# A change to a kernel

A Trainium2 kernel in raw Bass. Each change is traced through the code before it is run; then its result is given, and at the end why.

## The inputs

From the reference program:

~~~python
kernel_name = 'mk_macaron_d1_jaxref_r4_acb5e0'
_drawn_inputs = setup_inputs
def setup_inputs(seed: int=0):
    np.random.seed(seed)
    _w = jnp.asarray
    def _L0_attn_setup():
        import jax, jax.numpy as jnp
        import numpy as np
        B, S, D, H = (2, 512, 256, 16)
        DK = D // H
        NEG = -65504.0
        key = jax.random.key(seed)
        ks = jax.random.split(key, 5)
        scale = 1.0 / np.sqrt(D)
        return {'x': jax.random.normal(ks[0], (B, S, D), dtype=jnp.float32), 'W_q': jax.random.normal(ks[1], (D, D), dtype=jnp.float32) * scale, 'W_k': jax.random.normal(ks[2], (D, D), dtype=jnp.float32) * scale, 'W_v': jax.random.normal(ks[3], (D, D), dtype=jnp.float32) * scale, 'W_o': jax.random.normal(ks[4], (D, D), dtype=jnp.float32) * scale}
    _L0_attn_in = _L0_attn_setup()
    def _L0_ffn_setup():
        import jax, jax.numpy as jnp
        import numpy as np
        B, S, D = (4, 1024, 256)
        H = 1024
        RH = 256
        E = 16
        K = 2
        NS = 1
        def _swiglu(x, w1, w2, w3):
            return jax.nn.silu(x @ w1) * (x @ w2) @ w3
        key = jax.random.key(seed)
        ks = jax.random.split(key, 9)
        s = 0.02
        return {'x': jax.random.normal(ks[0], (B, S, D), dtype=jnp.float32), 'router_w': jax.random.normal(ks[1], (D, E), dtype=jnp.float32) * s, 'expert_bias': jnp.zeros((E,), dtype=jnp.float32), 'shared_w1': jax.random.normal(ks[2], (NS, D, H), dtype=jnp.float32) * s, 'shared_w2': jax.random.normal(ks[3], (NS, D, H), dtype=jnp.float32) * s, 'shared_w3': jax.random.normal(ks[4], (NS, H, D), dtype=jnp.float32) * s, 'routed_w1': jax.random.normal(ks[5], (E, D, RH), dtype=jnp.float32) * s, 'routed_w2': jax.random.normal(ks[6], (E, D, RH), dtype=jnp.float32) * s, 'routed_w3': jax.random.normal(ks[7], (E, RH, D), dtype=jnp.float32) * s}
    _L0_ffn_in = _L0_ffn_setup()
    _d = {'L0_attn_x': _L0_attn_in['x'], 'L0_attn_W_q': _L0_attn_in['W_q'], 'L0_attn_W_k': _L0_attn_in['W_k'], 'L0_attn_W_v': _L0_attn_in['W_v'], 'L0_attn_W_o': _L0_attn_in['W_o'], 'L0_ffn_router_w': _L0_ffn_in['router_w'], 'L0_ffn_expert_bias': _L0_ffn_in['expert_bias'], 'L0_ffn_shared_w1': _L0_ffn_in['shared_w1'], 'L0_ffn_shared_w2': _L0_ffn_in['shared_w2'], 'L0_ffn_shared_w3': _L0_ffn_in['shared_w3'], 'L0_ffn_routed_w1': _L0_ffn_in['routed_w1'], 'L0_ffn_routed_w2': _L0_ffn_in['routed_w2'], 'L0_ffn_routed_w3': _L0_ffn_in['routed_w3']}
    _x0 = _d['L0_attn_x']
    _d['L0_attn_x'] = jax.random.normal(jax.random.fold_in(jax.random.key(seed), 1), (8, 512, 256), dtype=_x0.dtype)
    del _x0
    return _d
def setup_inputs(seed=0):
    import zlib
    import numpy as np
    out = dict(_drawn_inputs(seed))
    spreads = {'L0_ffn_expert_bias': (0.0, 0.54)}
    factors = {'L0_ffn_router_w': 5.86,
     'L0_ffn_routed_w1': 4.339,
     'L0_ffn_routed_w2': 4.295,
     'L0_ffn_routed_w3': 4.292}
    for name, (base, spread) in spreads.items():
        noise = np.random.default_rng([zlib.crc32(name.encode()), seed]).standard_normal(out[name].shape)
        drawn = base * np.exp(spread * noise) if base else spread * noise
        out[name] = jnp.asarray(drawn.astype(out[name].dtype))
    for name, factor in factors.items():
        out[name] = (out[name] * factor).astype(out[name].dtype)
    return out
~~~

## The kernel

This version passes the check below. Parts that the changes do not touch are left out, as marked.

~~~python
import math
from contextlib import ExitStack
import concourse.bass as bass
from concourse import mybir
P = 128
F32 = mybir.dt.float32
F32R = mybir.dt.float32r
BF16 = mybir.dt.bfloat16
I32 = mybir.dt.int32
U32 = mybir.dt.uint32
ALU = mybir.AluOpType
ACT = mybir.ActivationFunctionType
AX = mybir.AxisListType
CT = 4
CHUNK = CT * P
EPS = 1e-5
TOPK = 2
class Shapes:
    def __init__(self, x, router_w, shared_w1, routed_w1):
        self.B, self.S, self.D = x.shape
        self.T = self.B * self.S
        self.NT = self.T // P
        self.NC = self.T // CHUNK
        self.KD = self.D // P
        self.E = router_w.shape[1]
        self.RH = routed_w1.shape[2]
        self.KR = self.RH // P
        self.SH = shared_w1.shape[-1]
        self.JS = self.SH // P
        most = (self.T * TOPK + self.E * (P - 1)) // P
        self.NB = -(-most // 4) * 4
        assert self.S == CHUNK and self.D % P == 0 and self.RH == self.D
class Mem:
    def __init__(self, nc, ctx, tag=""):
        self.nc, self.ctx, self.tag = nc, ctx, tag
    def sb(self, name, shape, dt=F32):
        return self.ctx.enter_context(self.nc.sbuf_tensor(self.tag + name, shape, dt))
    def ps(self, name, shape, dt=F32):
        return self.ctx.enter_context(self.nc.psum_tensor(self.tag + name, shape, dt))
    def sem(self, name):
        return self.nc.alloc_semaphore(self.tag + name)
    def sems(self, name, n):
        return [self.sem(f"{name}{i}") for i in range(n)]
def setup(nc, z, g, dram):
    with ExitStack() as ctx:
# ... lines 46 to 49 left out
        KD, E = z.KD, z.E
        @block.gpsimd
        def _(pool):
            n = [0]
            def done(ins):
                n[0] += 1
                ins.then_inc(made, 1)
                pool.wait_ge(made, n[0])
            done(nc.gpsimd.memset(g.ident[:], 0.0))
            done(nc.gpsimd.affine_select(out=g.ident[:], in_=g.ident[:], compare_op=ALU.not_equal, fill=1.0,
                                         base=0, pattern=[[-1, P]], channel_multiplier=1))
            done(nc.gpsimd.memset(g.before[:], 1.0))
            done(nc.gpsimd.affine_select(out=g.before[:], in_=g.before[:], compare_op=ALU.is_gt, fill=0.0,
                                         base=0, pattern=[[1, P]], channel_multiplier=-1))
            done(nc.gpsimd.memset(g.ones[:], 1.0))
            done(nc.gpsimd.memset(g.zero[:], 0.0))
# ... lines 66 to 74 stand in the diff
        def _(sp):
            n = 0
            def load(dst, src):
                nonlocal n
                sp.dma_start(dst, src).then_inc(loaded, 16)
                n += 16
            load(g.rw[:], dram.router_w.rearrange("(k p) e -> p k e", p=P))
            load(g.bias[:], dram.expert_bias.rearrange("(o e) -> o e", o=1).to_broadcast([P, E]))
            sp.wait_ge(loaded, n)
def norm_first(nc, z, g, dram, x_src):
    with ExitStack() as ctx:
        m = Mem(nc, ctx, "nf_")
        x = m.sb("x", [P, z.NT * z.D])
# ... lines 88 to 95 left out
        x_in = m.sems("x_in", 2)
# ... lines 97 to 105 left out
        xn_out = m.sems("xn_out", 2)
        block = ctx.enter_context(nc.Block())
        @block.sync
        def _(sp):
            def load(c, u):
                sp.dma_start(x[:, bass.ds(c * (CT * z.D), CT * z.D)].rearrange("p (t d) -> p t d", d=z.D),
                             x_src[bass.ds(c * CHUNK, CHUNK), :].rearrange("(t p) d -> p t d", p=P)
                             ).then_inc(x_in[u], 16)
            def store(c, c2, u, more):
                sp.wait_ge(normed, c + 1)
                sp.sem_inc(g.held, 1)
                sp.dma_start(dram.xn[bass.ds(c * CHUNK, CHUNK), :].rearrange("(t p) d -> p t d", p=P), xn[:, u]
                             ).then_inc(xn_out[u], 16)
                if more:
                    sp.wait_ge(x_in[u], c2 * 16 + 32)
                    sp.sem_inc(g.held, 1)
                    load(c + 4, u)
                sp.wait_ge(xnT_in, c + 1)
                sp.sem_inc(g.held, 1)
                sp.dma_start(dram.xnT[:, :, bass.ds(c * CHUNK, CHUNK)], xnT[:, u]).then_inc(xn_out[u], 16)
# ... lines 126 to 130 left out
            with sp.Fori(0, z.NC // 2 - 2) as c2:
                for u in range(2):
                    store(c2 * 2 + u, c2, u, True)
            for c in range(z.NC - 4, z.NC):
                store(c, c // 2, c % 2, False)
            for u in range(2):
                sp.wait_ge(xn_out[u], 32 * (z.NC // 2))
        @block.vector
        def _(dve):
            def tile(c, t):
                return x[:, bass.ds(c * (CT * z.D) + t * z.D, z.D)]
            def moments(c, c2, u):
# ... lines 143 to 146 left out
                dve.sem_inc(g.held, 1)
# ... lines 148 to 150 left out
            def normalize(c, c2, u, first):
# ... lines 152 to 154 left out
                for t in range(CT):
                    ins = nc.vector.tensor_scalar(xn[:, u, t, :], tile(c, t), mv[:, u, t, 0:1],
                                                  rstd[:, u, t:t + 1], ALU.subtract, ALU.mult)
                ins.then_inc(normed, 1)
            def logits(c):
                dve.wait_ge(logit, c + 1)
                nc.vector.tensor_copy(g.logits[:, bass.ds(c * (CT * z.E), CT * z.E)],
                                      psL[:, 0:CT * z.E]).then_inc(logit_in, 1)
# ... lines 163 to 170 left out
            with dve.Fori(1, z.NC // 2 - 1) as c2:
                for u in range(2):
                    chunk(c2 * 2 + u, c2, u, False)
            chunk(z.NC - 2, z.NC // 2 - 1, 0, False)
            normalize(z.NC - 1, z.NC // 2 - 1, 1, False)
            logits(z.NC - 3)
            logits(z.NC - 2)
            logits(z.NC - 1)
        @block.gpsimd
        def _(pool):
            with pool.Fori(0, z.NC // 2) as c2:
                for u in range(2):
                    c = c2 * 2 + u
                    pool.wait_ge(var, c + 1)
                    nc.gpsimd.tensor_tensor(veps[:, u, :], mv[:, u, :, 1], g.eps[:, 0:CT], ALU.add).then_inc(eps_in, 1)
# ... lines 186 to 188 left out
        def _(pe):
# ... lines 190 to 198 left out
            def route(c, u, first):
# ... lines 200 to 202 left out
                for t in range(CT):
                    for k in range(z.KD):
                        ins = pe.matmul(psL[:, t * z.E:(t + 1) * z.E], xnT[:, u, k, t * P:(t + 1) * P],
# ... lines 206 to 210 left out
            with pe.Fori(1, z.NC // 2) as c2:
# ... lines 212 to 214 left out
            route(z.NC - 1, 1, False)
        @block.scalar
        def _(act):
# ... lines 218 to 225 left out
            with act.Fori(1, z.NC // 2) as c2:
                for u in range(2):
                    chunk(c2 * 2 + u, c2, u, False)
def feed_forward(nc, z, g, dram, tag, x_src, fill, out):
    KD, KR, E, NT, RH = z.KD, z.KR, z.E, z.NT, z.RH
    TE = NT * E
    NB, NC = z.NB, z.NC
    BEHIND = NC - 3
    with ExitStack() as ctx:
        m = Mem(nc, ctx, tag)
        ew12 = m.sb("ew12", [P, E, KD, 2 * RH])
        ew3 = m.sb("ew3", [P, E, KR, z.D])
        ewf = ew12[:].rearrange("p e k n -> p (e k n)")
        used = [0]
        def early(shape):
            at, n = used[0], math.prod(shape)
            used[0] += n
            axes = dict(zip("abc", shape))
            names = " ".join(axes)
            return ewf[:, at:at + n].rearrange(f"p ({names}) -> p {names}", **axes)
        raw12 = early([KD, 2, z.SH])
        raw3 = early([z.JS, z.D])
        sw12 = m.sb("sw12", [P, 2, KD, 2, z.SH], F32R)
        sw3 = m.sb("sw3", [P, 2, z.JS, z.D], F32R)
# ... lines 250 to 255 left out
        score, sel, tmp, one1, one2 = (early([NT, E]) for _ in range(5))
        count, upto = early([E, NT]), early([E, NT])
        both = m.sb("both", [P, NT, E], BF16)
        top = m.sb("top", [P, 6, NT])
        small = m.sb("small", [P, 8, E])
        small_i = m.sb("small_i", [P, 2, E], I32)
# ... lines 262 to 269 stand in the diff
        yr = xq[:, 0:2].rearrange("p u t d -> p (u t) d")
        assert used[0] <= E * KD * 2 * RH and KD * CHUNK == 4 * z.D and CHUNK == 2 * RH
        GS = 4
        GW = CT * TOPK * z.D
        yg = ewf[:, 0:GS * GW].rearrange("p (s t k d) -> p s t k d", s=GS, t=CT, k=TOPK)
        acc = ewf[:, GS * GW:GS * GW + 2 * CT * z.D].rearrange("p (u t d) -> p u t d", u=2, t=CT)
        xb0 = GS * GW + 2 * CT * z.D
        xb = ewf[:, xb0:xb0 + (NC - BEHIND) * CT * z.D].rearrange("p (u t d) -> p u t d", u=NC - BEHIND, t=CT)
# ... lines 278 to 280 left out
        psR, psC = bank[6], bank[7]
        rUp, rTx, rTh, rY = bank[0:2], bank[2], bank[3], bank[4:6]
        sw_in = m.sems("sw_in", 6)
# ... lines 284 to 290 left out
        xr_ld = m.sems("xr_ld", 2)
        sh_st = m.sems("sh_st", 2)
# ... lines 293 to 305 left out
        sh_done = m.sem("sh_done")
        xb_ld = m.sems("xb_ld", NC - BEHIND)
        xq_ld = m.sems("xq_ld", 4)
        scat = m.sems("scat", 4)
        all_scat = m.sem("all_scat")
        xs_ld = m.sems("xs_ld", 4)
# ... lines 312 to 314 left out
        rs_done = m.sem("rs_done")
        rh_done = m.sem("rh_done")
        th_done = m.sem("th_done")
        hT_ev = m.sem("hT_ev")
        dn_done = m.sem("dn_done")
# ... lines 320 to 331 stand in the diff
            assert (NB // 4 - 2) % 3 == 0
            with eng.Fori(0, (NB // 4 - 2) // 3) as turn:
                for part in range(3):
                    for r in range(4):
                        body(turn * 3 + (part + 1), r, lambda lag: True)
            for n in range(NB - 4, LAST + 1):
                body(n // 4, n % 4, lambda lag, n=n: 0 <= n - lag < NB)
        def chunks_before(eng, body):
            for c in range(BEHIND):
                body(c, c // 2, c % 2, c == 0, False)
        def chunks_behind(eng, body):
            for c in range(BEHIND, NC):
                body(c, c // 2, c % 2, c == BEHIND, c == NC - 1)
        HALF = z.SH // 2
        cols = [(w, h) for h in range(2) for w in range(2)]
        PIECES = ([(raw12[:, :, w, h * HALF:(h + 1) * HALF], sw12[:, :, :, w, h * HALF:(h + 1) * HALF])
                   for w, h in cols]
                  + [(raw3[:, h * (z.JS // 2):(h + 1) * (z.JS // 2)], sw3[:, :, h * (z.JS // 2):(h + 1) * (z.JS // 2)])
                     for h in range(2)])
        @block.sync
        def _(sp):
            def load_x(c):
                sp.dma_start(rawx[:], dram.xnT[:, :, bass.ds(c * CHUNK, CHUNK)]).then_inc(rawx_ld, 16)
            def load_res(c, u):
                sp.dma_start(xr[:, u], x_src[bass.ds(c * CHUNK, CHUNK), :].rearrange("(t p) d -> p t d", p=P)
                             ).then_inc(xr_ld[u], 16)
            def store(c, u):
                sp.wait_ge(sh_done, c * 4 + 8)
                sp.sem_inc(g.held, 1)
                sp.dma_start(dram.sh[bass.ds(c * CHUNK, CHUNK), :].rearrange("(t p) d -> p t d", p=P), xr[:, u]
                             ).then_inc(sh_st[u], 16)
            load_x(0)
            wsrc = [w.rearrange("(k p) n -> p k n", p=P) for w in (dram.shared_w1, dram.shared_w2, dram.shared_w3)]
            for i, (w, h) in enumerate(cols):
                sp.dma_start(PIECES[i][0], wsrc[w][:, :, h * HALF:(h + 1) * HALF]).then_inc(sw_in[i], 16)
            for h in range(2):
                sp.dma_start(PIECES[4 + h][0], wsrc[2][:, h * (z.JS // 2):(h + 1) * (z.JS // 2), :]
# ... lines 369 to 373 left out
            PER = E // (BEHIND - 1)
            assert PER * (BEHIND - 1) == E
            def load_expert(e):
                for dst, src in ((ew12[:, e, :, 0:RH], dram.routed_w1), (ew12[:, e, :, RH:], dram.routed_w2),
                                 (ew3[:, e], dram.routed_w3)):
                    sp.dma_start(dst, src[e].rearrange("(k p) n -> p k n", p=P)).then_inc(ew_in, 16)
            def fetch(q, r):
# ... lines 381 to 390 stand in the diff
                if c == 2:
# ... lines 392 to 397 stand in the diff
                    sp.wait_ge(sh_st[c % 2], c // 2 * 16)
                    load_res(c, c % 2)
            sp.wait_ge(x_lo, BEHIND + 1)
            sp.wait_ge(all_scat, 1)
            for r in range(4):
                fetch(0, r)
            store(BEHIND - 1, (BEHIND - 1) % 2)
# ... lines 405 to 413 stand in the diff
                sp.dma_start(xb[:, i], x_src[bass.ds((BEHIND + i) * CHUNK, CHUNK), :].rearrange("(t p) d -> p t d", p=P)
                             ).then_inc(xb_ld[i], 16)
            for u in range(2):
                sp.wait_ge(sh_st[u], 16 * ((BEHIND + 1 - u) // 2))
            def load_acc(c, u):
                sp.dma_start(acc[:, u], dram.sh[bass.ds(c * CHUNK, CHUNK), :].rearrange("(t p) d -> p t d", p=P)
                             ).then_inc(acc_ld[u], 16)
# ... lines 421 to 442 stand in the diff
        def _(pool):
            for i, (raw, parts) in enumerate(PIECES[2:]):
                pool.wait_ge(w_hi, i + 3)
                nc.gpsimd.tensor_tensor(parts[:, 1], raw, parts[:, 0], ALU.subtract).then_inc(w_lo, 1)
            HT = CT // 2
            NH = NT // HT
            def load(h):
                pool.dma_start(xq[:, h % 4], dram.xn[bass.ds(h * HT * P, HT * P), :].rearrange("(t p) d -> p t d", p=P)
                               ).then_inc(xq_ld[h % 4], 16)
            def send(h):
                pool.wait_ge(xq_ld[h % 4], 16 * (h // 4 + 1))
                pool.sem_inc(g.held, 1)
                for t in range(HT):
                    for k in range(TOPK):
                        at = TOPK * (h * HT + t) + k
                        nc.gpsimd.indirect_dma_start(
                            dram.xs, bass.IndirectOffsetOnAxis(ap=g.slot[:, at:at + 1], axis=0),
                            xq[:, h % 4, t, :], None).then_inc(scat[h % 4], 16)
            per = 16 * HT * TOPK
            for h in range(4):
                load(h)
            if fill:
                for b0 in range(0, NB, 8):
                    pool.dma_start(dram.xs[b0 * P:(b0 + 8) * P, :].rearrange("(b p) d -> p b d", p=P),
                                   g.zero[:].rearrange("p (o d) -> p o d", o=1).to_broadcast([P, 8, z.D])
                                   ).then_inc(g.filled, 16)
                pool.wait_ge(g.filled, 16 * (NB // 8))
                pool.sem_inc(g.held, 1)
            pool.wait_ge(placed, 1)
            pool.sem_inc(g.held, 1)
            for h in range(NH):
                send(h)
                if h >= 1 and h + 3 < NH:
                    pool.wait_ge(scat[(h - 1) % 4], per * ((h - 1) // 4 + 1))
                    load(h + 3)
# ... lines 478 to 502 stand in the diff
                act.wait_ge(rawx_ld, c * 16 + 16)
                nc.scalar.copy(xparts[:, u, 0], rawx[:]).then_inc(x_hi, 1)
            nc.scalar.activation(score.rearrange("p t e -> p (t e)"), g.logits[:], ACT.Sigmoid).then_inc(scored, 1)
            split_x(0, 0)
            for i, (raw, parts) in enumerate(PIECES):
                act.wait_ge(sw_in[i], 16)
                nc.scalar.copy(parts[:, 0], raw).then_inc(w_hi, 1)
            def chunk(c, c2, u, fresh, last):
                for j in range(z.JS):
                    n = c * z.JS + j
# ... lines 513 to 519 left out
            act.sem_inc(xT_ev, 1)
            def step(q, r, has):
                i = q * 4 + r
                if has(0):
                    act.wait_ge(rup_done, i + 3)
                    nc.scalar.activation(silr[:, r % 2, :], rUp[r % 2][:, 0:RH], ACT.Silu).then_inc(rs_done, 1)
# ... lines 526 to 535 left out
        def _(dve):
            dve.sem_inc(h_done, 2)
            dve.sem_inc(sh_done, 4)
            n = [0]
            def link(ins):
                n[0] += 1
                ins.then_inc(rt, 1)
                dve.wait_ge(rt, n[0])
            v = nc.vector
            over_t = lambda a: a.rearrange("p (o e) -> p o e", o=1).to_broadcast([P, NT, E])
            over_e = lambda a: a.rearrange("p (t o) -> p t o", o=1).to_broadcast([P, NT, E])
# ... lines 547 to 549 left out
            def largest(k):
                link(v.tensor_reduce(top[:, k, :], sel, AX.X, ALU.max))
                link(v.tensor_tensor(tmp, sel, over_e(top[:, k, :]), ALU.is_equal))
            def first_of(k, one):
                link(v.tensor_tensor(tmp, tmp, over_t(g.rev[:]), ALU.mult))
                link(v.tensor_reduce(top[:, 2 + k, :], tmp, AX.X, ALU.max))
                link(v.tensor_tensor(one, over_t(g.rev[:]), over_e(top[:, 2 + k, :]), ALU.is_equal))
            def biased():
                dve.wait_ge(scored, 1)
                link(v.tensor_tensor(sel, score, over_t(g.bias[:]), ALU.add))
                largest(0)
            def without_first():
                link(v.scalar_tensor_tensor(sel, one1, -3.0e38, sel, ALU.mult, ALU.add))
                largest(1)
            def second():
                first_of(1, one2)
                link(v.tensor_tensor(both[:], one1, one2, ALU.add))
                dve.sem_inc(picked, 1)
            def gates(k, one):
                link(v.tensor_tensor(tmp, score, one, ALU.mult))
                link(v.tensor_reduce(top[:, 4 + k, :], tmp, AX.X, ALU.add))
                link(v.tensor_scalar(g.gate[:, :, k], top[:, 4 + k, :], 0.5, None, ALU.mult))
            def tile_counts():
                dve.wait_ge(ranked, 1)
                link(v.tensor_copy(count, psC[:, :].rearrange("p (t e) -> p e t", e=E)))
                link(v.tensor_tensor_scan(upto.rearrange("p e t -> p (e t)"), g.keep[:].rearrange("p e t -> p (e t)"),
                                          count.rearrange("p e t -> p (e t)"), 0.0, ALU.mult, ALU.add))
            def expert_blocks():
                link(v.tensor_scalar(small[:, 0, :], upto[:, :, NT - 1], float(P - 1), None, ALU.add))
                link(v.tensor_copy(small_i[:, 0, :], small[:, 0, :]))
                link(v.tensor_single_scalar(small_i[:, 1, :], small_i[:, 0, :], int(math.log2(P)),
                                            ALU.logical_shift_right))
                link(v.tensor_copy(small[:, 1, :], small_i[:, 1, :]))
                link(v.memset(small[:, 2, :], 1.0))
                link(v.tensor_tensor_scan(small[:, 3, :], small[:, 2, :], small[:, 1, :], 0.0, ALU.mult, ALU.add))
                link(v.tensor_tensor(small[:, 4, :], small[:, 3, :], small[:, 1, :], ALU.subtract))
                link(v.tensor_scalar(small[:, 5, :], small[:, 4, :], float(P), None, ALU.mult))
            def ranks():
                link(v.tensor_tensor(upto, upto, count, ALU.subtract))
                link(v.tensor_tensor(upto, upto, small[:, 5, :].rearrange("p (e o) -> p e o", o=1)
                                     .to_broadcast([P, E, NT]), ALU.add))
                link(v.tensor_tensor(sel, psR[:, :].rearrange("p (t e) -> p t e", e=E),
                                     upto.rearrange("p e t -> p t e"), ALU.add))
            def slots():
                for k, one in enumerate((one1, one2)):
                    link(v.tensor_tensor(tmp, sel, one, ALU.mult))
# ... lines 596 to 604 stand in the diff
                link(v.tensor_copy(bexp_i[:], bexp[:]))
            def residual(c):
                if c < BEHIND:
                    dve.wait_ge(xr_ld[c % 2], c // 2 * 16 + 16)
                    rows = xr[:, c % 2]
                else:
                    dve.wait_ge(xb_ld[c - BEHIND], 16)
                    if c == NC - 1:
                        dve.wait_ge(summed, NC)
                    rows = xb[:, c - BEHIND]
                for t in range(CT):
                    if t % 2 == 0:
                        dve.wait_ge(o_done, c * CT + t + 2)
                    v.scalar_tensor_tensor(rows[:, t, :], psO[t], 0.5, rows[:, t, :],
                                           ALU.mult, ALU.add).then_inc(sh_done, 1)
            def routing(n):
# ... lines 621 to 638 left out
                elif n in (11, 12):
                    gates(n - 11, (one1, one2)[n - 11])
                    if n == 12:
                        dve.sem_inc(weighed, 1)
            def chunk(c, c2, u, fresh, last):
                for j in range(z.JS):
                    n = c * z.JS + j
                    dve.wait_ge(s_done, n + 1)
                    dve.wait_ge(b_done, n + 1)
                    v.tensor_tensor(hid[:, j % 2], sil[:, j % 2, :], psB[j % 2][:, :], ALU.mult).then_inc(h_done, 1)
                    dve.wait_ge(h_hi, n + 1)
                    v.tensor_tensor(hparts[:, j % 2, 1], hid[:, j % 2], hparts[:, j % 2, 0], ALU.subtract
                                    ).then_inc(h_lo, 1)
                    if j == 0 and not fresh:
                        residual(c - 1)
                    if j == 3 and not last:
# ... lines 655 to 660 stand in the diff
            COMBINE_AT = {FIRST_HALF[c] + k: (c, k) for c in range(NC) for k in range(TOPK)}
            def combine(c, k):
                base = acc[:, c % 2] if c < BEHIND else xb[:, c - BEHIND]
                if k == 0:
                    if c < BEHIND:
                        dve.wait_ge(acc_ld[c % 2], c // 2 * 16 + 16)
                    else:
# ... lines 668 to 675 stand in the diff
                    ins = v.scalar_tensor_tensor(base[:, t, :], yg[:, c % GS, t, k, :],
                                                 g.gate[:, c * CT + t:c * CT + t + 1, k], base[:, t, :],
                                                 ALU.mult, ALU.add)
                    if k == 0:
                        ins.then_inc(mid, 1)
                if k == 1:
                    ins.then_inc(summed, 1)
            low_x(0, 0)
            for i, (raw, parts) in enumerate(PIECES[:2]):
                dve.wait_ge(w_hi, i + 1)
                v.tensor_tensor(parts[:, 1], raw, parts[:, 0], ALU.subtract).then_inc(w_lo01, 1)
            chunks_before(dve, chunk)
            residual(BEHIND - 1)
# ... lines 689 to 696 stand in the diff
                    dve.wait_ge(th_done, i)
                    v.tensor_copy(hrT[:, (r - 1) % 2, :], rTh[:, 0:KR * P]).then_inc(hT_ev, 1)
                if has(0):
                    dve.wait_ge(rs_done, i + 1)
                    v.tensor_tensor(hr[:, r % 2, :], silr[:, r % 2, :], rUp[r % 2][:, RH:2 * RH], ALU.mult
                                    ).then_inc(rh_done, 1)
# ... lines 703 to 709 stand in the diff
            residual(NC - 1)
        @block.tensor
        def _(pe):
            pe.sem_inc(tx_done, 4)
            pe.sem_inc(rup_done, 2)
            def rank():
                pe.wait_ge(picked, 1)
# ... lines 717 to 722 stand in the diff
                for w, ps, sem in ((0, psA, a_done), (1, psB, b_done)):
                    if first and j == 0:
                        pe.wait_ge(w_lo01, w + 1)
                    if first and j == z.JS // 2:
                        pe.wait_ge(w_lo, w + 1)
# ... lines 728 to 734 left out
            def down(c, j, first):
                n = c * z.JS + j
                if first and j % (z.JS // 2) == 0:
                    pe.wait_ge(w_lo, 3 + j // (z.JS // 2))
                pe.wait_ge(h_hi, n + 1)
                for t in range(CT):
                    if j == 0 and t % 2 == 0:
                        pe.wait_ge(sh_done, c * CT + t + 2)
# ... lines 743 to 746 left out
                for t in range(CT):
                    ins = pe.matmul(psO[t], hparts[:, j % 2, 1, t * P:(t + 1) * P], sw3[:, 0, j, :],
                                    start=False, stop=(j == z.JS - 1), skip_group_check=True)
                    if j == z.JS - 1:
                        ins.then_inc(o_done, 1)
            def chunk(c, c2, u, fresh, last):
                pe.wait_ge(x_lo, c + 1)
                for j in range(z.JS):
                    up(c, u, j, fresh)
                    if j > 0:
# ... lines 757 to 764 stand in the diff
            pe.wait_ge(ew_in, 3 * 16 * E)
            w12 = ewf
            w3 = ew3[:].rearrange("p e k n -> p (e k n)")
            def turn_x(q, r):
                i = q * 4 + r
# ... lines 770 to 774 left out
            def expert(i):
                return pe.value_load(bexp_i[0:1, bass.ds(i, 1)], min_val=0, max_val=E - 1)
            def step(q, r, has):
                i = q * 4 + r
                if has(0):
# ... lines 780 to 782 left out
                    for k in range(KD):
                        ins = pe.matmul(rUp[r % 2][:, :], xsT[:, r % 2, k * P:(k + 1) * P],
                                        w12[:, bass.ds(e * (KD * 2 * RH) + k * 2 * RH, 2 * RH)],
# ... lines 786 to 799 left out
                if has(2):
                    e = expert(i - 2)
                    pe.wait_ge(hT_ev, i)
                    pe.wait_ge(y_done, i - 1)
                    for k in range(KR):
                        ins = pe.matmul(rY[r % 2][:, 0:z.D], hrT[:, r % 2, k * P:(k + 1) * P],
                                        w3[:, bass.ds(e * (KR * z.D) + k * z.D, z.D)],
# ... lines 807 to 810 left out
            pe.wait_ge(rh_done, NB + 2)
            pe.wait_ge(xT_ev, NB + 1)
            pe.wait_ge(hT_ev, NB + 1)
            pe.wait_ge(y_done, NB + 2)
            chunks_behind(pe, chunk)
            down(NC - 1, z.JS - 1, False)
class Names:
    pass
def residents(nc, z, ctx):
    m = Mem(nc, ctx)
    g = Names()
    g.held = m.sem("held")
    g.filled = m.sem("filled")
    g.zero = m.sb("zero", [P, z.D])
    g.rw = m.sb("rw", [P, z.KD, z.E])
    g.bias = m.sb("bias", [P, z.E])
    g.ident = m.sb("ident", [P, P])
    g.before = m.sb("before", [P, P], BF16)
    g.ones = m.sb("ones", [P, P], BF16)
    g.mhalf = m.sb("mhalf", [P, CT])
# ... lines 831 to 838 stand in the diff
    g.gate = m.sb("gate", [P, z.NT, TOPK])
    return g
def scratch(nc, z):
    d = Names()
    d.xn = nc.dram_tensor("xn_rows", [z.T, z.D], F32).ap()
    d.xnT = nc.dram_tensor("xn_turned", [P, z.KD, z.T], F32).ap()
    d.x1 = nc.dram_tensor("x1_rows", [z.T, z.D], F32).ap()
# ... lines 846 to 852 stand in the diff
    H, DK = 16, 16
    HG = 4
    NG = H // HG
    HD = HG * DK
    MASK = -1.0e30
    NB_ = z.B
    TG = NB_ * NG
    QSCALE = float(DK) ** -0.5
# ... lines 861 to 876 left out
    def value_of(i, s):
        ahead, at, t = {2: (1, 8, 0), 3: (1, 8, 1), 0: (0, 8, 2), 1: (0, 2, 3)}[i % NG]
        c = ours(i // NG + ahead, 0, NB_)
        return (c, t) if s == at and c is not None else None
# ... lines 881 to 898 left out
    with ExitStack() as ctx:
# ... lines 900 to 943 left out
        x1_ld = m.sems("x1_ld", 2)
# ... lines 945 to 951 left out
        aux_full = m.sems("aux_full", RINGX)
        aux_free = m.sems("aux_free", RINGX)
        laid = m.sems("laid", KEEP)
        s1_done = m.sem("s1_done")
        mx_done = m.sem("mx_done")
        max_ld = m.sems("max_ld", 2)
# ... lines 958 to 962 left out
        o_ld = m.sems("o_ld", 2)
# ... lines 964 to 982 left out
        def columns(part, k, i, a):
            lo = HD * i + 32 * a
            return wqk[:, part, k, :, lo:lo + 32].rearrange("p g (d j) -> p g d j", j=2)
        def given(k, i, a):
            return wraw[:, k, i, :].rearrange("p (g j a d) -> p g a d j", g=NG, j=2, a=2)[:, :, a]
        def rows(ap, c):
            return ap[bass.ds(c * CHUNK, CHUNK), :].rearrange("(t p) d -> p t d", p=P)
        @block.sync
        def _(sp):
            def load_x1(c):
                sp.dma_start(x1[:, c % 2], rows(dram.x1, c)).then_inc(x1_ld[c % 2], 16)
            def load_res(c):
                sp.dma_start(xres[:], rows(dram.x1, c)).then_inc(xr_ld, 16)
            def lay_out(G):
# ... lines 997 to 999 left out
                def put(dst, src):
                    sp.dma_start(dst, src).then_inc(laid[s], 16)
                def part(qp, kp, at):
                    for a in range(2):
                        to = 64 * a + DK * at
                        if qp is not None:
                            put(q[to:to + DK, :, :], qp[32 * a:32 * a + 32, :])
                        if kp is not None:
                            put(k[to:to + DK, a:HG:2, :], kp[HD + 32 * a:HD + 32 * a + 32, :])
                if G >= KEEP:
                    sp.wait_ge(s2_done, (G - KEEP + 1) * UN)
                for a in range(2):
                    at = 64 * a + 3 * DK
                    put(q[at:at + 1].rearrange("o p (x n) -> o (p x) n", n=D),
# ... lines 1014 to 1021 left out
            def lay_max(G):
                sp.wait_ge(*gone("max", G))
                for a in range(2):
                    at = 64 * a + 3 * DK
                    sp.dma_start(qT[at:at + 1, G % KEEP, :, :].bitcast(F32),
                                 mT[8 * a:8 * a + 8, G % 2, :].bitcast(F32)).then_inc(max_ld[G % 2], 16)
            def take_out(G):
# ... lines 1029 to 1032 left out
                at = (gr % 2) * HD
                for dst, lo in ((av, 0), (sums, 1)):
                    sp.dma_start(dst[at:at + HD, gr // 2, :], oT[lo:P:2, G % 2, :]).then_inc(o_ld[G % 2], 16)
# ... lines 1036 to 1039 left out
            sp.dma_start(wo[:], dram.W_o.rearrange("(k p) n -> p k n", p=P)).then_inc(wo_in, 16)
            load_res(0)
            sp.wait_ge(cleared, 5)
            for s in range(KEEP):
                for h in range(HG):
                    at = 64 * (h % 2) + 3 * DK
# ... lines 1046 to 1048 left out
            for i in ROUNDS:
                c, gr = i // NG, i % NG
                for s in range(UN):
# ... lines 1052 to 1056 left out
                    if gr == 0 and s == 3 and 0 <= c - 2 < NB_:
                        for k in range(KD):
                            sp.wait_ge(*gone("turn2", (c - 2, k)))
                        sp.dma_start(dram.xnT[:, :, bass.ds((c - 2) * CHUNK, CHUNK)], xnT2[:]).then_inc(xnT2_st, 16)
                    if s == AT_PROJ and proj_of(i, s) is not None:
                        lay_out(i + 2)
                    if gr == 3 and s == 6 and 0 <= c - 1 < NB_:
                        sp.wait_ge(normed2, c)
                        sp.dma_start(rows(dram.xn, c - 1), xn2[:]).then_inc(xn2_st, 16)
                    if s == AT_VALUES + 2 and 0 <= i - 1 < TG:
                        take_out(i - 1)
                    if gr == 2 and s == 10 and 0 <= c - 1 < NB_:
                        for u in range(2):
                            sp.wait_ge(*gone("out", (c - 1, u)))
                        sp.dma_start(rows(dram.x2, c - 1), xres[:]).then_inc(x2_st, 16)
# ... lines 1072 to 1080 left out
        def _(pool):
            p = nc.gpsimd
            def cut(G, n):
# ... lines 1084 to 1087 left out
                pool.sem_inc(g.held, 1)
                own = pT[:, i % SLOTS, 0:heads * w].rearrange("p (h x) -> p h x", h=heads)[:, :, 0:P]
                p.affine_select(out=own, in_=own, compare_op=ALU.is_ge, fill=0.0,
                                base=0, pattern=[[0, heads], [1, P]], channel_multiplier=-1).then_inc(cut_done, 1)
            def deviation(i, c, var, eps, rs):
                pool.wait_ge(var, c + 1)
                p.tensor_tensor(veps[:, i, :], mv[:, i, :, 1], g.eps[:, 0:CT], ALU.add).then_inc(eps, 1)
# ... lines 1095 to 1097 left out
            def done(ins):
                n[0] += 1
                ins.then_inc(made, 1)
                pool.wait_ge(made, n[0])
# ... lines 1102 to 1105 left out
            done(p.affine_select(out=identb[:], in_=identb[:], compare_op=ALU.not_equal, fill=1.0,
                                 base=0, pattern=[[-1, P]], channel_multiplier=1))
            done(p.memset(maskq[:], 0.0))
            done(p.affine_select(out=maskq[:], in_=maskq[:], compare_op=ALU.is_ge, fill=MASK,
                                 base=0, pattern=[[0, HG], [-1, P]], channel_multiplier=1))
            pool.sem_inc(consts, 1)
# ... lines 1112 to 1183 left out
        def _(dve):
            v = nc.vector
            def moments(i, src, count, var):
# ... lines 1187 to 1189 left out
                dve.sem_inc(g.held, 1)
# ... lines 1191 to 1193 left out
            def normalize(i, dst, src, done):
# ... lines 1195 to 1197 left out
                ins.then_inc(done, 1)
# ... lines 1199 to 1223 left out
            def scale(c, k):
# ... lines 1225 to 1228 left out
                v.tensor_tensor(attnT[:, k, :], av[:, k, :], rec[:], ALU.mult).then_inc(scaled, 1)
            def residual(c, u):
# ... lines 1231 to 1235 left out
                v.tensor_tensor(own, own, bank("out", (c, u))[:], ALU.add).then_inc(sem, 1)
# ... lines 1237 to 1296 left out
        def _(pe):
# ... lines 1298 to 1335 left out
            PARTS = ((0, 0), (0, 1), (1, 0))
# ... lines 1337 to 1434 left out
def macaron_kernel(nc, x, W_q, W_k, W_v, W_o, router_w, expert_bias, shared_w1, shared_w2, shared_w3,
# ... lines 1436 to 1438 left out
    dram = scratch(nc, z)
    dram.router_w, dram.expert_bias = router_w, expert_bias
    dram.shared_w1, dram.shared_w2, dram.shared_w3 = shared_w1[0], shared_w2[0], shared_w3[0]
    dram.routed_w1, dram.routed_w2, dram.routed_w3 = routed_w1, routed_w2, routed_w3
    dram.W_q, dram.W_k, dram.W_v, dram.W_o = W_q, W_k, W_v, W_o
# ... lines 1444 to 1472 left out
~~~

## The check

Each version is built for the chip and then run in the instruction-level simulator with its race detector on. The run must end, and the outputs must be finite and agree with the reference within bounds. A version can fail by a data race, a semaphore race, a deadlock, NaN or inf, wrong values, a read of memory that it has not written, or a refusal by the build. The simulator fills memory that was never written with NaN and refuses most reads of bytes that still belong to an earlier tile.

## Change 1, to the kernel above

~~~diff
--- before.py
+++ after.py
@@ -66,9 +66,11 @@
             done(nc.gpsimd.memset(g.mhalf[:], -0.5))
             done(nc.gpsimd.memset(g.eps[:], EPS))
             done(nc.gpsimd.iota(g.rev_i[:], pattern=[[-1, E]], base=E, channel_multiplier=0))
-            done(nc.gpsimd.iota(g.blk_i[:], pattern=[[1, z.NB]], base=0, channel_multiplier=0))
+            done(nc.gpsimd.iota(g.blk_i[:], pattern=[[1, P]], base=0, channel_multiplier=0))
             done(nc.gpsimd.tensor_copy(g.rev[:], g.rev_i[:]))
             done(nc.gpsimd.tensor_copy(g.blk[:], g.blk_i[:]))
+            done(nc.gpsimd.iota(g.row_i[:], pattern=[[0, 1]], base=0, channel_multiplier=1))
+            done(nc.gpsimd.tensor_copy(g.row[:], g.row_i[:]))
             done(nc.gpsimd.memset(g.keep[:], 1.0))
             done(nc.gpsimd.memset(g.keep[:, :, 0:1], 0.0))
         @block.sync
@@ -262,8 +264,24 @@
         bexp = m.sb("bexp", [1, NB])
         bexp_i = m.sb("bexp_i", [1, NB], I32)
         slot_f = m.sb("slot_f", [P, NT, TOPK])
+        home = m.sb("home", [P, NB], U32)
         xq = m.sb("xq", [P, 4, CT // 2, z.D])
         bcmp = early([NB, E])[0:1]
+        QN = 8
+        IN_A, IN_B = QN * P // 2, QN * 3 * NB // 2
+        far0 = E * KD * 2 * RH - 2 * (IN_A + IN_B) - 4 * NT * TOPK - 2 * NB
+        assert used[0] <= far0
+        far_experts = E - -(-(E * KD * 2 * RH - far0) // (KD * 2 * RH))
+        pos_f, blk_f = (ewf[:, far0 + i * NT * TOPK:far0 + (i + 1) * NT * TOPK] for i in range(2))
+        far1 = far0 + 2 * NT * TOPK
+        inA = [ewf[:, far1 + i * IN_A:far1 + (i + 1) * IN_A].bitcast(BF16).rearrange("p (q n) -> p q n", q=QN)
+               for i in range(2)]
+        far2 = far1 + 2 * IN_A
+        inB = [ewf[:, far2 + i * IN_B:far2 + (i + 1) * IN_B].bitcast(BF16)
+               .rearrange("p (q v n) -> p q v n", q=QN, v=3) for i in range(2)]
+        far3 = far2 + 2 * IN_B
+        slot_i = ewf[:, far3:far3 + 2 * NT * TOPK].bitcast(I32).rearrange("p (i n) -> p i n", i=2)
+        home_f = ewf[:, far3 + 2 * NT * TOPK:far3 + 2 * NT * TOPK + 2 * NB].rearrange("p (i n) -> p i n", i=2)
         xs = rawx[:].rearrange("p k (s d) -> p (k s) d", d=z.D)
         silr, hr = sil[:, 0].rearrange("p (s d) -> p s d", s=2), sil[:, 1].rearrange("p (s d) -> p s d", s=2)
         xsT, hrT = hid[:, 0].rearrange("p (s d) -> p s d", s=2), hid[:, 1].rearrange("p (s d) -> p s d", s=2)
@@ -320,12 +338,17 @@
         y_done = m.sem("y_done")
         y_st = m.sems("y_st", 4)
         acc_ld = m.sems("acc_ld", 2)
-        y_ld = m.sems("y_ld", 2 * GS)
+        y_ld = m.sems("y_ld", GS)
+        y_free = m.sem("y_free")
+        inv_made = m.sem("inv_made")
+        inv_done = m.sem("inv_done")
+        homed = m.sem("homed")
         mid = m.sem("mid")
         summed = m.sem("summed")
         out_st = m.sems("out_st", 2)
         block = ctx.enter_context(nc.Block())
         LAST = NB + 1
+        PARTS, INVERT_AT = NT * TOPK // QN, 13
         def steps(eng, body):
             for r in range(4):
                 body(0, r, lambda lag, n=r: 0 <= n - lag < NB)
@@ -381,10 +404,6 @@
                 sp.wait_ge(tx_done, q * 4 + r + 1)
                 sp.sem_inc(g.held, 1)
                 sp.dma_start(xs[:, r], dram.xs[bass.ds(q * (4 * P) + r * P, P), :]).then_inc(xs_ld[r], 16)
-            def put(q, r):
-                sp.wait_ge(y_done, q * 4 + r + 3)
-                sp.sem_inc(g.held, 1)
-                sp.dma_start(dram.ys[bass.ds(q * (4 * P) + r * P, P), :], yr[:, r]).then_inc(y_st[r], 16)
             for c in range(2, BEHIND + 1):
                 sp.wait_ge(x_lo, c)
                 load_x(c)
@@ -392,6 +411,8 @@
                     sp.wait_ge(weighed, 1)
                     sp.wait_ge(w_lo, 4)
                 for e in range((c - 2) * PER, (c - 1) * PER):
+                    if e == far_experts:
+                        sp.wait_ge(homed, 1)
                     load_expert(e)
                 store(c - 2, c % 2)
                 if c < BEHIND:
@@ -405,9 +426,6 @@
             with sp.Fori(0, NB // 4 - 1) as q:
                 for r in range(4):
                     fetch(q + 1, r)
-                    put(q, r)
-            for r in range(4):
-                put(NB // 4 - 1, r)
             sp.wait_ge(tx_done, NB + 4)
             load_x(BEHIND + 1)
             for i in range(NC - BEHIND):
@@ -421,22 +439,31 @@
             def store_out(c, u, src):
                 sp.dma_start(out[bass.ds(c * CHUNK, CHUNK), :].rearrange("(t p) d -> p t d", p=P), src
                              ).then_inc(out_st[u], 16)
+            def load_y(c):
+                sp.dma_start(yg[:, c % GS], dram.yk[bass.ds(c * (CT * TOPK * P), CT * TOPK * P), :]
+                             .rearrange("(t k p) d -> p t k d", k=TOPK, p=P)).then_inc(y_ld[c % GS], 16)
             load_acc(0, 0)
+            for r in range(4):
+                sp.wait_ge(y_st[r], 16 * (NB // 4))
+            load_y(0)
             load_acc(1, 1)
+            load_y(1)
+            load_y(2)
             sp.wait_ge(x_lo, BEHIND + 2)
             load_x(BEHIND + 2)
-            for c in range(BEHIND):
+            load_y(3)
+            for c in range(NC):
                 sp.wait_ge(summed, c + 1)
-                store_out(c, c % 2, acc[:, c % 2])
-                if c + 2 < BEHIND:
-                    sp.wait_ge(out_st[c % 2], c // 2 * 16 + 16)
-                    load_acc(c + 2, c % 2)
-            for c in range(BEHIND, NC):
-                sp.wait_ge(summed, c + 1)
-                sp.wait_ge(sh_done, c * CT + CT + 4)
-                store_out(c, c % 2, xb[:, c - BEHIND])
-            for r in range(4):
-                sp.wait_ge(y_st[r], 16 * (NB // 4 + 1))
+                if c < BEHIND:
+                    store_out(c, c % 2, acc[:, c % 2])
+                    if c + 2 < BEHIND:
+                        sp.wait_ge(out_st[c % 2], c // 2 * 16 + 16)
+                        load_acc(c + 2, c % 2)
+                else:
+                    sp.wait_ge(sh_done, c * CT + CT + 4)
+                    store_out(c, c % 2, xb[:, c - BEHIND])
+                if c + GS < NC:
+                    load_y(c + GS)
             for u in range(2):
                 sp.wait_ge(out_st[u], 16 * (NC // 2))
         @block.gpsimd
@@ -478,25 +505,16 @@
             for s in range(4):
                 pool.wait_ge(scat[s], per * (NH // 4))
             pool.sem_inc(all_scat, 1)
-            def gather(c):
-                if c >= GS:
-                    pool.wait_ge(summed, c - (GS - 1))
-                    pool.sem_inc(g.held, 1)
-                for t in range(CT):
-                    if t % HT == 0 and c > 0:
-                        pool.wait_ge(y_ld[2 * ((c - 1) % GS) + t // HT], per * ((c - 1) // GS + 1))
-                        pool.sem_inc(g.held, 1)
-                    for k in range(TOPK):
-                        at = TOPK * (c * CT + t) + k
-                        nc.gpsimd.indirect_dma_start(
-                            yg[:, c % GS, t, k, :], None, dram.ys,
-                            bass.IndirectOffsetOnAxis(ap=g.slot[:, at:at + 1], axis=0)
-                        ).then_inc(y_ld[2 * (c % GS) + t // HT], 16)
-            for r in range(4):
-                pool.wait_ge(y_st[r], 16 * (NB // 4 + 1))
+            pool.wait_ge(homed, 1)
+            for i in range(NB):
+                pool.wait_ge(y_done, i + 3)
                 pool.sem_inc(g.held, 1)
-            for c in range(NC):
-                gather(c)
+                if i >= 2:
+                    pool.wait_ge(y_st[(i - 2) % 4], 16 * ((i - 2) // 4 + 1))
+                    pool.sem_inc(y_free, 1)
+                nc.gpsimd.indirect_dma_start(
+                    dram.yk, bass.IndirectOffsetOnAxis(ap=home[:, i:i + 1], axis=0), yr[:, i % 4, :], None
+                ).then_inc(y_st[i % 4], 16)
         @block.scalar
         def _(act):
             def split_x(c, u):
@@ -596,9 +614,38 @@
                     link(v.tensor_reduce(slot_f[:, :, k], tmp, AX.X, ALU.add))
                 link(v.tensor_copy(g.slot[:], slot_f[:].rearrange("p t k -> p (t k)")))
                 dve.sem_inc(placed, 1)
+            def places():
+                link(v.tensor_copy(slot_i[:, 0, :], slot_f[:].rearrange("p t k -> p (t k)")))
+                link(v.tensor_single_scalar(slot_i[:, 1, :], slot_i[:, 0, :], int(math.log2(P)),
+                                            ALU.logical_shift_right))
+                link(v.tensor_copy(blk_f, slot_i[:, 1, :]))
+                link(v.scalar_tensor_tensor(pos_f, blk_f, -float(P), slot_f[:].rearrange("p t k -> p (t k)"),
+                                            ALU.mult, ALU.add))
+            def marks(i):
+                q = slice(i * QN, i * QN + QN)
+                if i >= 2:
+                    dve.wait_ge(inv_done, i - 1)
+                A, B = inA[i % 2], inB[i % 2]
+                wide = lambda a, n: a.rearrange("p (q o) -> p q o", o=1).to_broadcast([P, QN, n])
+                flat = lambda a, n: a.rearrange("p (o n) -> p o n", o=1).to_broadcast([P, QN, n])
+                v.tensor_tensor(A, wide(pos_f[:, q], P), flat(g.blk[:], P), ALU.is_equal).then_inc(inv_made, 1)
+                link(v.tensor_tensor(B[:, :, 0, :], wide(blk_f[:, q], NB), flat(g.blk[:, 0:NB], NB), ALU.is_equal))
+                v.tensor_tensor(B[:, :, 1, :], B[:, :, 0, :], wide(g.blk[:, q], NB), ALU.mult).then_inc(inv_made, 1)
+                v.tensor_scalar(B[:, :, 2, :], B[:, :, 0, :], g.row[:, 0:1], None, ALU.mult).then_inc(inv_made, 1)
+            def homes():
+                dve.wait_ge(inv_done, NT * TOPK // QN)
+                taken, part, row = (psR[:, i * NB:(i + 1) * NB] for i in range(3))
+                link(v.tensor_scalar(home_f[:, 1, :], taken, -1.0, 1.0, ALU.mult, ALU.add))
+                link(v.tensor_scalar(home_f[:, 0, :], home_f[:, 1, :], float(NT * TOPK * P), g.row[:, 0:1],
+                                     ALU.mult, ALU.add))
+                link(v.tensor_tensor(home_f[:, 0, :], home_f[:, 0, :], home_f[:, 1, :], ALU.mult))
+                link(v.scalar_tensor_tensor(home_f[:, 1, :], part, float(P), home_f[:, 0, :], ALU.mult, ALU.add))
+                link(v.tensor_tensor(home_f[:, 0, :], row, home_f[:, 1, :], ALU.add))
+                link(v.tensor_copy(home[:], home_f[:, 0, :]))
+                dve.sem_inc(homed, 1)
             def block_experts():
                 link(v.tensor_tensor(bcmp, small[0:1, 3, :].rearrange("p (o e) -> p o e", o=1).to_broadcast([1, NB, E]),
-                                     g.blk[0:1, :].rearrange("p (b o) -> p b o", o=1).to_broadcast([1, NB, E]),
+                                     g.blk[0:1, 0:NB].rearrange("p (b o) -> p b o", o=1).to_broadcast([1, NB, E]),
                                      ALU.is_le))
                 link(v.tensor_reduce(bexp[:], bcmp, AX.X, ALU.add))
                 link(v.tensor_scalar(bexp[:], bexp[:], float(E - 1), None, ALU.min))
@@ -655,6 +702,12 @@
                         low_x(1 - u, c + 1)
                     if c < 2:
                         routing(n)
+                    if n >= INVERT_AT and (n - INVERT_AT) % 2 == 0 and (n - INVERT_AT) // 2 < PARTS:
+                        if n == INVERT_AT:
+                            places()
+                        marks((n - INVERT_AT) // 2)
+                    if n == INVERT_AT + 2 * PARTS + 2:
+                        homes()
                     if (n - BEHIND * z.JS) in COMBINE_AT:
                         combine(*COMBINE_AT[n - BEHIND * z.JS])
             FIRST_HALF = [3, 6, 8, 11, 14, 16, 19, 22]
@@ -668,8 +721,7 @@
                         dve.wait_ge(xb_ld[c - BEHIND], 16)
                         if c < NC - 1:
                             dve.wait_ge(sh_done, c * CT + CT + 4)
-                    for b in range(2):
-                        dve.wait_ge(y_ld[2 * (c % GS) + b], 16 * (CT // 2) * TOPK * (c // GS + 1))
+                    dve.wait_ge(y_ld[c % GS], 16 * (c // GS + 1))
                 else:
                     dve.wait_ge(mid, c * CT + CT)
                 for t in range(CT):
@@ -689,8 +741,7 @@
             dve.sem_inc(rh_done, 2)
             dve.sem_inc(hT_ev, 1)
             dve.sem_inc(y_done, 2)
-            for r in range(4):
-                dve.sem_inc(y_st[r], 16)
+            dve.sem_inc(y_free, 4)
             def step(q, r, has):
                 i = q * 4 + r
                 if has(1):
@@ -703,7 +754,7 @@
                 if has(2):
                     s = (r - 2) % 4
                     dve.wait_ge(dn_done, i - 1)
-                    dve.wait_ge(y_st[s], (q * 16 if r < 2 else q * 16 + 16))
+                    dve.wait_ge(y_free, i - 1)
                     v.tensor_copy(yr[:, s, :], rY[r % 2][:, 0:z.D]).then_inc(y_done, 1)
             steps(dve, step)
             chunks_behind(dve, chunk)
@@ -717,6 +768,13 @@
                 marks = both[:].rearrange("p t e -> p (t e)")
                 pe.matmul(psR[:, 0:TE], g.before[:, :], marks, start=True, stop=True)
                 pe.matmul(psC[:, 0:TE], g.ones[:, :], marks, start=True, stop=True).then_inc(ranked, 1)
+            def invert(i):
+                pe.wait_ge(inv_made, 3 * i + 3)
+                for q in range(QN):
+                    ins = pe.matmul(psR[:, 0:3 * NB], inA[i % 2][:, q, :],
+                                    inB[i % 2][:, q, :, :].rearrange("p v n -> p (v n)"),
+                                    start=(i == 0 and q == 0), stop=(i == PARTS - 1 and q == QN - 1))
+                ins.then_inc(inv_done, 1)
             def up(c, u, j, first):
                 n = c * z.JS + j
                 pe.wait_ge(h_done, n + 1)
@@ -757,8 +815,11 @@
                         down(c, j - 1, fresh)
                     elif not fresh:
                         down(c - 1, z.JS - 1, False)
-                    if isinstance(c, int) and c == 0 and j == 4:
+                    if c == 0 and j == 4:
                         rank()
+                    at = c * z.JS + j - INVERT_AT - 2
+                    if at >= 0 and at % 2 == 0 and at // 2 < PARTS:
+                        invert(at // 2)
             chunks_before(pe, chunk)
             down(BEHIND - 1, z.JS - 1, False)
             pe.wait_ge(sh_done, BEHIND * CT + 4)
@@ -831,8 +892,10 @@
     g.eps = m.sb("eps", [P, CT])
     g.rev_i = m.sb("rev_i", [P, z.E], I32)
     g.rev = m.sb("rev", [P, z.E])
-    g.blk_i = m.sb("blk_i", [P, z.NB], I32)
-    g.blk = m.sb("blk", [P, z.NB])
+    g.blk_i = m.sb("blk_i", [P, P], I32)
+    g.blk = m.sb("blk", [P, P])
+    g.row_i = m.sb("row_i", [P, 1], I32)
+    g.row = m.sb("row", [P, 1])
     g.keep = m.sb("keep", [P, z.E, z.NT])
     g.logits = m.sb("logits", [P, z.NT * z.E])
     g.slot = m.sb("slot", [P, z.NT * TOPK], U32)
@@ -846,7 +909,7 @@
     d.x2 = nc.dram_tensor("x2_rows", [z.T, z.D], F32).ap()
     d.sh = nc.dram_tensor("x_plus_shared", [z.T, z.D], F32).ap()
     d.xs = nc.dram_tensor("rows_by_slot", [z.NB * P, z.D], F32).ap()
-    d.ys = nc.dram_tensor("outputs_by_slot", [z.NB * P, z.D], F32).ap()
+    d.yk = nc.dram_tensor("outputs_by_choice", [(z.NT * TOPK + 1) * P, z.D], F32).ap()
     return d
 def attention(nc, z, g, dram):
     KD, E, D = z.KD, z.E, z.D
~~~

### Trace

1. Hunks in order.
- setup: `g.blk` iota widened to 128; new `g.row` (partition index).
- Allocation: `home` [128, NB] U32; `pos_f`, `blk_f`, `inA`, `inB`, `slot_i`, `home_f` as views at the far end of `ewf`; `far_experts`.
- Semaphores: `y_ld` 8 to 4; new `y_free`, `inv_made`, `inv_done`, `homed`; `PARTS`, `INVERT_AT`.
- SP: `put` and its calls removed; `homed` wait before expert `far_experts`; `load_y` from `dram.yk`; merged store loop.
- Pool: gather replaced by a scatter of `yr` through `home`.
- DVE: `places`, `marks`, `homes`; hooks in `chunk`; new `y_ld` wait; `y_st` pre-increments replaced by `y_free`.
- PE: `invert` accumulates into `psR`.
- Residents widened; `ys` becomes `yk`.

2. Constants. T=4096, NT=32, NC=8, E=16, JS=8, most=(8192+2032)//128=79, NB=80, BEHIND=5, PER=4, PARTS=8. IN_A=512, IN_B=960. far0=16384−2944−256−160=13024. far_experts=16−ceil(3360/1024)=12; expert 12 starts at 12288, below far0, expert 11 ends at 12288. `used`: raw12 4096, raw3 2048, seven of 512 = 3584, bcmp 1280, total 11008 plus whatever lines 250 to 255 add, which are left out. The last view ends at 13024+128+1024+1920+128+160=16384. SBUF grows by about 0.7 KiB per partition; the total cannot be formed. `yk` has 65·128=8320 rows.

3. Arithmetic of `homes`. In an occupied cell taken=1, so home_f1=0, home_f0=0, and the result is part·128+row. In a free cell home_f1=1, home_f0=8192+partition, part=row=0. Indices within one scatter are therefore unique, and padding goes to rows 8192 to 8319. `load_y(c)` reads rows (t k p) from c·1024, matching at=2(4c+t)+k. Values in bf16 are at most 127 and exact. 3·NB=240 columns fit one bank. Each instruction has at most one PSUM input; both pointer scalars are fp32. The values are right.

4. `marks`/`invert` ordering and deadlock. marks(i) runs at n=13+2i (13 to 27), invert(i) at PE n=15+2i (15 to 29), homes at n=31. invert(i) needs `inv_made` ≥ 3i+3: 3 for i=0, 24 for i=7; each marks gives three. marks(2) at n=17 waits `inv_done` ≥ 1, given at PE n=15; marks(7) waits for 6, given by invert(5) at n=25. PE's up(n) needs `h_done` ≥ n+1 with 2 pre-added, so DVE at n−2 suffices, and down needs only `h_hi`/`h_lo` of n−1, produced before the hook. No cycle. Is `psR` still read by `ranks` when invert(0) overwrites it? The routing schedule at lines 621 to 638 is left out; the printed stage n=11,12 is `gates`, and `inv_made` fires on DVE instructions after it, each earlier step being linked. `B[:, :, 0, :]` is linked before its two readers. `homes` waits for 8. Closed by those waits.

5. Far region against expert loads. Experts 12 to 15 load at c=5 behind `sp.wait_ge(homed, 1)`; `homed` follows the linked copy into `home`, which follows `inv_done`=8. Does SP blocking there starve DVE? At c=5 SP has issued load_x(5) and earlier stores; homes sits in chunk 3, needing load_res(2) and x chunk 4, both issued at earlier c. The wait releases. Experts 8 to 11 (8192 to 12288) load at c=4 and miss the far region.

6. `yr` slot reuse. Block i is copied at DVE step i+2 with `y_free` ≥ (i+2)−1 = i+1. With 4 pre-added, blocks 0 to 3 pass. Block 4 needs 5: Pool's first increment, at i=2, after `y_st[0]` ≥ 16, scatter 0 complete. Block 79 needs 80, the 76th increment at Pool i=77, after scatter 75 (slot 3) is complete. Pool at i waits `y_done` ≥ i+3, the copy of block i, which needs Pool at i−2. No cycle. `y_st[s]` values: scatter i+2 on the same semaphore is issued after the wait at i, so each wait is exact. Final count per slot is 20·16=320=16·(NB//4), as SP waits. First use of `yr` over `xq`: block data descends from `fetch`, behind `all_scat`, unchanged.

7. Scatter against scatter in `dram.yk`. Occupied cells give distinct rows across all blocks. Free cells give row 8192+partition in every block. Are two such scatters ordered? Before issuing scatter i Pool waits only `y_st[(i - 2) % 4]`, so scatter i−1 may still be in flight. Occupied slots number 8192 = 64 full blocks' worth; expert blocks total at most 79 and typically about 72 (64 plus about half a block per expert), so the last blocks are wholly free. Block 79 is always wholly free, and block 78 is free unless the total reaches 79, in which case it is an expert's partial last block with free cells. Scatters 78 and 79 then both write rows in 8192 to 8319. The last check: `y_done` ≥ 82 and `y_st[1]` ≥ 320 precede scatter 79, covering scatter 77; neither concerns scatter 78, whose semaphore is `y_st[2]`. Could the chain through DVE order them? The copy of block 79 needs `y_free` ≥ 80, which covers scatter 75 only. The Trainium skill, DMA: Bandwidth & Descriptors, states that DMAs on one queue start in order but an earlier one need not have finished writing, and that only the completion semaphore orders them. The old `put` wrote each block to its own rows of `ys`, with no shared rows. These are two unordered DRAM writes to the same bytes. The rows are never read, so the outputs are unaffected, but the accesses race. Earlier pairs can occur where an expert with under 128 tokens follows another expert's partial block.

8. Removed waits. `gather` waited `summed` ≥ c−3 before refilling `yg`; `load_y(c+GS)` follows `summed` ≥ c+1, the same count for chunk c+4. `y_ld[s]` reaches 16 then 32, matching the combine wait. `load_y(0)` overwrites expert weights in `ewf`, behind all `y_st` at 320, which follows the last expert matmul through `dn_done` and `y_done`. All rows 0 to 8191 of `yk` are written before being read. `load_y(3)` behind `x_lo` ≥ 7 is needed at combine n=11, later than low_x at j=3. In the second call of `feed_forward`, the `yk` rewrites follow the first call's reads across block boundaries.

9. Weighing. Shapes, values, semaphore counts and slot reuse close. The open fault is the write-after-write between consecutive scatters on the dump rows, present for any routing through the trailing free blocks, with no line ordering them. No earlier fault follows from the printed lines. The forecast is a data race on `dram.yk`; a pass would need the detector to leave these overlapping indirect writes unreported.

Verdict before the run: it fails with a data race (chance of passing: 30 in 100).

### Result

The version failed with a data race.

~~~text
RaceCondition: Single-core race (core 0)
WRITE(outputs_by_choice) without proper synchronization with prior op WRITE(outputs_by_choice) that updates f1_y_st2 to 224, but this WRITE only waited on f1_y_st2 >= 208. Both are SDMA packets (numbered per (queue, engine) ring, over the whole run, in the order their producers registered them): prior is packet #144 on SWDGE queue 0 (qPoolDynamic) engine 0; current is packet #145 on SWDGE queue 0 (qPoolDynamic) engine 0: same ring (engine 0), but no packet from #144 up to (not including) #145 carries DMB or WB, and a bit on the later packet itself orders nothing before it. Remedy: DMB or WB on [cut]
Prior Instruction I-1492 :  PL DMACopy out=[dt.float32@outputs_by_choice_set:[[256, 8320], [1, 256]]] in=[dt.float32@f1_xq_set+512:[[2048, 128], [1, 256]], dt.uint32@f1_home_set+54:[[80, 128], [1, 1]], R[Pool_last_index_1490]] queue=qPoolDynamic mode=Copy oob_is_err=True cce_op=AluOpType.bypass single_packet=False ant_dge_precooked=False  update:S[f1_y_st2]+=16
Current Instruction I-1499 :  PL DMACopy out=[dt.float32@outputs_by_choice_set:[[256, 8320], [1, 256]]] in=[dt.float32@f1_xq_set+768:[[2048, 128], [1, 256]], dt.uint32@f1_home_set+55:[[80, 128], [1, 1]], R[Pool_last_index_1497]] queue=qPoolDynamic mode=Copy oob_is_err=True cce_op=AluOpType.bypass single_packet=False ant_dge_precooked=False  update:S[f1_y_st3]+=16
~~~

## Trying a fix

Step 7 found it: block 54's scatter brings `f1_y_st2` to 224; block 55's waited only for 208, block 50's count. Both write spare rows of `outputs_by_choice`. Pool must wait for scatter i−1. SP also lost `put`'s `y_done` wait before `xb` and `acc` overwrite `ewf`.

~~~diff
--- before.py
+++ after.py
@@ -428,4 +428,5 @@
                     fetch(q + 1, r)
             sp.wait_ge(tx_done, NB + 4)
+            sp.wait_ge(y_done, NB + 2)
             load_x(BEHIND + 1)
             for i in range(NC - BEHIND):
@@ -510,6 +511,6 @@
                 pool.wait_ge(y_done, i + 3)
                 pool.sem_inc(g.held, 1)
-                if i >= 2:
-                    pool.wait_ge(y_st[(i - 2) % 4], 16 * ((i - 2) // 4 + 1))
+                if i >= 1:
+                    pool.wait_ge(y_st[(i - 1) % 4], 16 * ((i - 1) // 4 + 1))
                     pool.sem_inc(y_free, 1)
                 nc.gpsimd.indirect_dma_start(
~~~

Before scatter 55, Pool now waits for `y_st[2]` at 224, so no two scatters overlap. Copy j still needs `y_free` at j+1, now covering scatter j−4 exactly. `y_done` ends at 82, so SP's restored wait releases once the last copy is made, and neither wait closes a cycle. No space changes. The remaining risk is a fault past block 55 hidden by the first stop, in the new loads or in left-out lines; a pass is likely. Chance of passing: 84 in 100.

The patched version passed the check.

The run confirms that waiting for scatter i−1 removes the race, and that no later fault stops the check; the patched version was not run on a chip. It cures the fault but orders more than needed: scatters i−1 and i with no common row lose their overlap too. Distinct spare rows per block, in `homes` and `yk`, would keep it. The `y_done` hunk was never tested alone, so its need is not proven.

## Why change 1 failed

The deciding rule stands in the message and in the Trainium skill, DMA: Bandwidth & Descriptors: sharing a queue does not order two DMAs' writes; the completion semaphore does. In `homes` every block's free cells get rows 8192 + partition, so two scatters in flight can meet there and nowhere else. The old `put` gave each block its own rows of `ys`. By the code, `load_y` reads rows 0 to 8191 only, so the overlap corrupts no output and only the checker objects (chip not run).

The trace in hindsight. Step 7 decided it. It worked through blocks 78 and 79; the run stopped earlier, at 54 and 55, likely the case of its last sentence. Step 4 is false in "down needs only `h_hi`/`h_lo` of n−1": `down` also waits `sh_done` ≥ c·4+t+2 at j == 0, and `w_lo` when `first`; `residual(c - 1)` supplies the former before the hooks, so no cycle follows. Step 8 looked at `load_y(0)` but not at the `xb` loads and `load_acc(0, 0)`, which write `ewf` before the `y_st` waits and had lost `put`'s `y_done` wait; no run showed a fault there. Steps 2, 4 and 8 rested on left-out lines (`used`, the routing schedule, the second call); the patched version passes with them unchanged. Step 9's doubt is settled: the detector reports overlapping indirect writes.

To carry over. When a plain store becomes an indirect scatter with a dump target for padding, find from the wait before each issue which scatters can be in flight together, and compare their dump rows; here those are two consecutive scatters. Rows shared across scatters that can be in flight together are unordered writes, even if never read.
